# A change to a kernel

A Trainium2 kernel in raw Bass. Each change is traced through the code before it is run; then its result is given, and at the end why.

## The inputs

From the reference program:

~~~python
kernel_name = 'mk_seq_preln_d1_jaxref_r8_7ce3b1'
~~~

The reference program's inputs, by name, type and shape:

~~~text
L0_attn_x: float32 [4, 1024, 128]
L0_attn_Wqkv: float32 [128, 384]
L0_attn_Wout: float32 [128, 128]
L0_ffn_group_centroids: float32 [8, 128]
L0_ffn_expert_centroids: float32 [32, 128]
L0_ffn_bias: float32 [32]
L0_ffn_wg: float32 [32, 128, 256]
L0_ffn_wu: float32 [32, 128, 256]
L0_ffn_wd: float32 [32, 256, 128]
L0_ffn_sg: float32 [128, 256]
L0_ffn_su: float32 [128, 256]
L0_ffn_sd: float32 [256, 128]
~~~

## The kernel

This version passes the check below. Parts that the changes do not touch are left out, as marked.

~~~python
from collections import namedtuple
from contextlib import ExitStack
import concourse.bass as bass
from concourse import mybir
F32 = mybir.dt.float32
F32R = mybir.dt.float32r
BF16 = mybir.dt.bfloat16
U32 = mybir.dt.uint32
ALU = mybir.AluOpType
ACT = mybir.ActivationFunctionType
AX = mybir.AxisListType
P = 128
# ... lines 13 to 17 left out
Q_HI, Q_MID, Q_LO = slice(0, 7, 3), slice(1, 5, 3), slice(2, 3)
K_HI, K_MID, K_LO = slice(0, 3), slice(3, 5), slice(6, 7)
# ... lines 20 to 22 left out
NE, NGR, TOPG, TOPK = 32, 8, 4, 4
# ... lines 24 to 29 left out
def constants(N, T):
    import numpy as np
    cap = max(1, int(N / NE * TOPK * 1.25))
    p = np.arange(P)
    theta = (1.0 / np.float32(10000.0) ** (np.arange(HALF, dtype=np.float32) / np.float32(HALF))).astype(np.float32)
    pos = (np.arange(N) % T).astype(np.float32)
    freq = (pos[:, None] * theta[None, :]).astype(np.float32)
    per_tile = lambda a: a.reshape(N // P, P, HALF).transpose(1, 0, 2).reshape(P, -1)
    pen = np.zeros((P, N // P), np.float32)
    pen[PEN_ROW::STRIP, ::T // P] = NEG
    kb = np.arange(P)[None, :]
    qb = np.arange(WIN)[:, None]
    comb = np.zeros((P, P), np.float32)
    comb[:WIN] = np.where((kb > qb) & (kb <= qb + WIN), 0.0, NEG)
    head_rows = np.zeros((P, H), np.float32)
    for part in range(3):
        head_rows[WIN + part * H:WIN + (part + 1) * H] = np.eye(H)
    fields = {
        "cos": per_tile(np.cos(freq)),
        "sin": per_tile(np.sin(freq)),
        "pen": pen,
        "ident": np.eye(P),
        "before": (p[:, None] < p[None, :]),
        "maskq": np.where((kb > p[:, None] % WIN) & (kb <= p[:, None] % WIN + WIN), 0.0, NEG),
        "comb": comb,
# ... lines 55 to 61 stand in the diff
        where[name] = (at, a.shape[1])
        at += a.shape[1]
    return np.concatenate([np.asarray(a, np.float32) for a in fields.values()], 1), where, cap
def block_kernel(nc, x, w_qkv, w_out, group_c, expert_c, bias, w_g, w_u, w_d, s_g, s_u, s_d, const, out, where, cap):
    BT, T, D = x.shape
    N = BT * T
    NT = N // P
# ... lines 69 to 89 stand in the diff
        def sem(name):
            return ctx.enter_context(nc.semaphore(name))
# ... lines 92 to 98 stand in the diff
            return cst[:, at:at + n]
        cos = field("cos").rearrange("p (t i) -> p t i", i=HALF)
        sin = field("sin").rearrange("p (t i) -> p t i", i=HALF)
# ... lines 102 to 108 stand in the diff
        before_b = sb("before_b", [P, P], BF16)
        ones_b = sb("ones_b", [P, P], BF16)
        maskq_b = sb("maskq_b", [P, P], BF16)
        comb_st = sb("comb_st", [P, H, P], BF16)
        comb_mv = sb("comb_mv", [P, 2, P], BF16)
        cent = sb("cent", [NGR + NE, D])
        cent_sq = sb("cent_sq", [NGR + NE, D])
        cent_n = sb("cent_n", [NGR + NE, 4])
        centT = sb("centT", [P, NGR + NE])
        bias_b = sb("bias_b", [P, NE])
# ... lines 119 to 143 left out
        on = sb("on", [P, 2, D])
        oT = sb("oT", [P, 2, P])
        xfe = sb("xfe", [P, 2, TOPK, ROW])
# ... lines 147 to 157 left out
        ed4 = sb("ed4", [P, 2, TOPK])
        ex4 = sb("ex4", [P, 2, TOPK])
        exs = sb("exs", [P, 2, 1])
        exr = sb("exr", [P, 1])
        oh = sb("oh", [P, TOPK, NE])
        msel = sb("msel", [P, 2, NE], BF16)
        macc = sb("macc", [P, 2, NE], BF16)
        ohp = sb("ohp", [P, TOPK, NE])
        posk = sb("posk", [P, TOPK])
        keep = sb("keep", [P, TOPK])
        slotf = sb("slotf", [P, TOPK])
        slotf2 = sb("slotf2", [P, TOPK])
        sidx = sb("sidx", [P, 2, TOPK], U32)
        sgw = sb("sgw", [P, FF])
        suw = sb("suw", [P, FF])
        sdw = sb("sdw", [P, 2, D])
        wgu = sb("wgu", [P, 2, 2, FF])
        wdn = sb("wdn", [P, 2, 2, D])
        sact = sb("sact", [P, 2, 2, 512])
        fill = sb("fill", [P, ST, ROW])
        xg = sb("xg", [P, 2, ST, ROW])
        wgu_parts = sb("wgu_parts", [P, 2, 2, 2, FF], F32R)
# ... lines 180 to 189 stand in the diff
        v_prev split_hi split_rest split_mid split_lo qkT_done qT_evac kT_evac k_prev p1_scores p1_reduced negm mT_done mT_evac
# ... lines 191 to 204 stand in the diff
        def hold(eng):
            eng.nop(nofuse=True)
        def attention_steps(eng, step):
            FIRST = 6
            LAST = FIRST + (NT - 1 - FIRST) // 2 * 2
            def straight(tau):
                step(tau, *[tile_of((tau - k) // 2, (tau - k) % 2) if 0 <= tau - k < NT else None
                            for k in range(-1, 5)])
            for tau in range(-1, FIRST):
                straight(tau)
            with eng.Fori(0, (LAST - FIRST) // 2) as i:
# ... lines 216 to 218 left out
            for tau in range(LAST, NT + 4):
                straight(tau)
        def lagged_steps(eng, step, count, ahead):
# ... lines 222 to 228 left out
            with eng.Fori(0, (LAST - FIRST) // 2) as i:
# ... lines 230 to 239 left out
        def _(sp):
            sp.dma_start(cst[:, :], const).then_inc(S.const_loaded, 16)
            sp.dma_start(x_all[:, 0:4, :], x_v[:, 0:4, :]).then_inc(S.x_first, 16)
            sp.wait_ge(S.wqkv_loaded, 16)
            sp.dma_start(x_all[:, 4:NT, :], x_v[:, 4:NT, :]).then_inc(S.x_loaded, 16)
            sp.dma_start(sgw[:, :], s_g).then_inc(S.w_loaded, 16)
            sp.dma_start(suw[:, :], s_u).then_inc(S.w_loaded, 16)
            sp.dma_start(sdw[:, :, :], s_d.rearrange("(c p) n -> p c n", c=2)).then_inc(S.w_loaded, 16)
            def load_wgu(e, c):
                sp.dma_start(wgu[:, c, 0], w_g[e]).then_inc(wgu_arrived[c], 16)
                sp.dma_start(wgu[:, c, 1], w_u[e]).then_inc(wgu_arrived[c], 16)
            def load_wdn(e, c):
# ... lines 252 to 263 stand in the diff
            for b in range(2):
                sp.wait_ge(dispatched[b], 16 * TOPK * (NT // 2))
            for e in range(2):
                load_slots(e, e)
            def reload(e, c):
                sp.wait_ge(S.xgT_done, 2 * (e - 1))
                sp.wait_ge(S.ypair_ready, e - 1)
                load_slots(e, c)
                sp.wait_ge(S.wgu_lo, e - 1)
                load_wgu(e, c)
            def reload_down(e, c):
                sp.wait_ge(S.down_done, e - 1)
                load_wdn(e, c)
            reload(2, 0)
            with sp.Fori(0, (NE - 4) // 2) as i:
                for k in (3, 4):
                    reload(2 * i + k, k % 2)
                    reload_down(2 * i + (k - 1), (k - 1) % 2)
            reload(NE - 1, 1)
            reload_down(NE - 2, 0)
# ... lines 284 to 300 stand in the diff
            g.memset(mhalf[:, :], -0.5).then_inc(S.cent_len, 1)
            g.memset(qk[:, :, :, :, :, :], 0.0).then_inc(S.fills, 1)
            g.memset(v_cur[:, :, :, :], 0.0).then_inc(S.fills, 1)
            g.memset(v_mix[:, :, :, :], 0.0).then_inc(S.fills, 1)
            pool.wait_ge(S.fills, 3)
            g.memset(qk[:, :, 0, :, 7, 0:1], 1.0).then_inc(S.fills, 1)
# ... lines 307 to 314 stand in the diff
            pool.wait_ge(S.cent_len, 2)
            g.tensor_tensor(cent_n[:, 2:3], cent_n[:, 1:2], mhalf[0:NGR + NE, 0:1], ALU.pow).then_inc(S.cent_len, 1)
            def step(tau, tn, tf, tp, ts, tw, tr):
                if tf is not None:
                    b = tf.b
                    pool.wait_ge(S.rope_ab, 3 * tf.n + 3)
                    wait(pool, S.split_hi, 2 * (tf.n - 1))
                    wait(pool, S.split_rest, tf.n - 1)
                    g.tensor_tensor(rr[:, b], ra[:, :], rb[:, :], ALU.add).then_inc(S.rope_r, 1)
                if tr is not None:
                    pool.wait_ge(S.xfT_evac, tr.n + 1)
                    hold(pool)
                    g.tensor_copy(xfT_all[:, bass.ts(tr.n, P)], xfT[:, tr.b]).then_inc(S.xfT_kept, 1)
# ... lines 328 to 336 left out
                    g.tensor_tensor(pout[:, c, lo:hi], pin[:, c, lo:hi], mhalf[:, lo:hi], ALU.pow)\
                     .then_inc(S.pow_done, 1)
                if tf is not None:
                    pool.wait_ge(S.split_mid, 2 * tf.n + 2)
                    r = r1[:, :].rearrange("p (w h d) -> p w h d", w=2, h=H)
                    g.tensor_tensor(qk[:, tf.b, 0, :, 2, :], r[:, 0], qk[:, tf.b, 0, :, 4, :], ALU.subtract)\
                     .then_inc(S.split_lo, 1)
                    g.tensor_tensor(qk[:, tf.b, 1, :, 6, :], r[:, 1], qk[:, tf.b, 1, :, 4, :], ALU.subtract)\
                     .then_inc(S.split_lo, 1)
# ... lines 346 to 352 stand in the diff
                        pool.wait_ge(S.filled, 16 * NE)
                    pool.wait_ge(S.slot_ready, tr.n + 1)
# ... lines 355 to 360 stand in the diff
                            out=slots_d, out_offset=bass.IndirectOffsetOnAxis(ap=sidx[:, tr.b, k:k + 1], axis=0),
# ... lines 362 to 395 stand in the diff
            act.dma_start(cent[0:NGR, :], group_c).then_inc(S.cent_loaded, 16)
            act.dma_start(cent[NGR:NGR + NE, :], expert_c).then_inc(S.cent_loaded, 16)
            act.dma_start(wqkv[:, :], w_qkv).then_inc(S.wqkv_loaded, 16)
            act.dma_start(wout[:, :], w_out).then_inc(S.attn_w_loaded, 16)
            act.dma_start(bias_b[:, :], bias.rearrange("(o e) -> o e", o=1).broadcast_to([P, NE]))\
               .then_inc(S.attn_w_loaded, 16)
            act.wait_ge(S.cent_loaded, 32)
            a.activation(cent_sq[:, :], cent[:, :], ACT.Square, accum_out=cent_n[:, 0:1]).then_inc(S.cent_sum, 1)
            act.wait_ge(S.const_loaded, 16)
            a.copy(comb_st[0:WIN], field("comb")[0:WIN].unsqueeze(1).broadcast_to([WIN, H, P])).then_inc(S.comb_cast, 1)
            a.copy(comb_st[WIN:WIN + 3 * H], field("head_rows")[WIN:WIN + 3 * H].unsqueeze(2)
                   .broadcast_to([3 * H, H, P])).then_inc(S.comb_cast, 1)
            def step(tau, tn, tf, tp, ts, tw, tr):
                def high_parts(w):
                    if tf is not None:
# ... lines 411 to 415 left out
                        a.copy(qk[:, tf.b, w, :, (Q_HI, K_HI)[w], :],
                               rr[:, tf.b, w * D:(w + 1) * D].rearrange("p (h d) -> p h d", h=H)
                               .unsqueeze(2).broadcast_to([P, H, 3, DH])).then_inc(S.split_hi, 1)
                def exponentials(u):
                    if ts is not None:
                        wait(act, S.pv_done, ts.n - 1)
                        act.wait_ge(S.p2_scores, NU * ts.n + (u + 1))
                        a.activation(pt[:, ts.b, u], bank[2 + u % 2][:, :], ACT.Exp, scale=QK_SCALE)\
                         .then_inc(S.exp_done, 1)
                if tr is not None:
# ... lines 426 to 428 left out
                    a.copy(xfT[:, tr.b], bank[4][:, 3 * D:3 * D + P]).then_inc(S.xfT_evac, 1)
                if tf is not None:
                    act.wait_ge(S.xnT_done, tf.n + 1)
                    wait(act, S.qkv_done, tf.n - 1)
                    a.copy(xnT[:, tf.b], bank[3][:, 2 * P:3 * P]).then_inc(S.xnT_evac, 1)
                if tp is not None:
# ... lines 435 to 437 left out
                    a.copy(kT[:, tp.b, :, WIN:SPAN], bank[6][:, :].bitcast(BF16).rearrange("p (g t) -> p g t", g=NG))\
                     .then_inc(S.kT_evac, 1)
                if tr is not None:
                    act.wait_ge(S.xf_ready, tr.n + 1)
                    a.copy(xfe[:, tr.b, 1:TOPK, 0:D], xfe[:, tr.b, 0:1, 0:D].broadcast_to([P, TOPK - 1, D]))\
                     .then_inc(S.xf_copied, 1)
                if tw is not None:
                    act.wait_ge(S.oT_done, tw.n + 1)
                    wait(act, S.wout_done, tw.n - 1)
                    a.copy(oT[:, tw.b], bank[3][:, 0:P]).then_inc(S.oT_evac, 1)
# ... lines 448 to 451 left out
                if tr is not None:
                    act.wait_ge(S.route, 12 * tr.n + 10)
                    wait(act, S.gate_done, 2 * (tr.n - 1))
                    a.activation(ex4[:, tr.b], ed4[:, tr.b], ACT.Exp, accum_out=exs[:, tr.b]).then_inc(S.gate_exp, 1)
                exponentials(2)
                exponentials(3)
                if ts is not None:
                    act.wait_ge(S.pv_done, ts.n + 1)
                    wait(act, S.pvT_done, ts.n - 1)
                    a.copy(pvT[:, ts.b], bank[7][:, :]).then_inc(S.pv_evac, 1)
                if tf is not None:
# ... lines 463 to 467 left out
                    a.copy(v_cur[:, b, :, 0:DH], v).then_inc(S.v_evac, 1)
                    a.copy(v_mix[WIN:P, b, :, 0:DH], v[0:WIN]).then_inc(S.v_evac, 1)
                    if not isinstance(tf.n, int) or tf.n:
                        act.wait_ge(S.v_evac, 2 * tf.n)
                        a.copy(v_mix[0:WIN, b, :, 0:DH], v_cur[WIN:P, 1 - b, :, 0:DH]).then_inc(S.v_prev, 1)
                if tp is not None:
                    act.wait_ge(S.mT_done, tp.n + 1)
                    wait(act, S.p2_scores, NU * (tp.n - 1))
                    a.copy(comb_mv[WIN:WIN + 3 * H, tp.b, :], bank[1][:, :].bitcast(BF16)[0:3 * H, 0:P])\
                     .then_inc(S.mT_evac, 1)
                if tf is not None:
                    wait(act, S.p2_scores, NU * (tf.n - 1))
                    act.wait_ge(S.qkT_done, 2 * tf.n + 1)
                    a.copy(qT[:, tf.b], bank[5][:, :].bitcast(BF16).rearrange("p (g t) -> p g t", g=NG))\
# ... lines 482 to 489 left out
            shared_steps(shared_step, 0, SHARED_EARLY)
            def expert_step(en, e, ed):
                def silu(ch):
                    for h in range(2):
                        act.wait_ge(S.gu_done, 8 * e.n + (4 * ch + 2 * h + 1))
                        a.activation(hact[:, e.b, h, ch * CH:(ch + 1) * CH], bank[2 + h][:, 0:CH], ACT.Silu)\
                         .then_inc(S.h_act, 1)
                if en is not None:
                    act.wait_ge(wgu_arrived[en.b], 32 * (en.half + 1))
                    wait(act, S.gu_done, 8 * (en.n - 1))
                    a.copy(wgu_parts[:, en.b, 0], wgu[:, en.b]).then_inc(S.wgu_hi, 1)
                if e is not None:
                    wait(act, S.down_done, e.n - 1)
                    silu(0)
# ... lines 504 to 521 stand in the diff
            pe.wait_ge(S.casts, 7)
            pe.wait_ge(S.wqkv_loaded, 16)
            pe.wait_ge(S.attn_w_loaded, 16 * 2)
            def step(tau, tn, tf, tp, ts, tw, tr):
                def first_scores(u):
                    s, g4 = u % NS, u // NS * 4
                    bk = bank[u % 2]
                    wait(pe, S.p1_reduced, NU * tp.n + (u - 1) if not isinstance(tp.n, int) or tp.n else u - 1)
                    if u == 1:
                        wait(pe, S.mT_evac, tp.n)
                    mm(bk[:, :].rearrange("p (c j) -> p c j", c=4), ident_b[:, :],
                       maskq_b[:, :].unsqueeze(1).broadcast_to([P, 4, P]), start=True, stop=False,
                       skip_group_check=True)
                    rows = slice(STRIP * s, STRIP * (s + 1))
# ... lines 536 to 542 left out
                def second_scores(u):
# ... lines 544 to 549 left out
                    rows = slice(STRIP * s, STRIP * (s + 1))
# ... lines 551 to 578 left out
                if tr is not None:
                    pe.wait_ge(S.xf_ready, tr.n + 1)
                    pe.wait_ge(S.v_evac, min(2 * (tr.n + 4), 2 * NT) if isinstance(tr.n, int) else 2 * (tr.n + 4))
                    nc.tensor.transpose(bank[4][:, 3 * D:3 * D + P], xfe[:, tr.b, 0, 0:D], ident[:, :])\
# ... lines 583 to 590 left out
                if tr is not None:
                    pe.wait_ge(S.xfT_evac, tr.n + 1)
                    pe.wait_ge(S.pv_evac, min(tr.n + 2, NT) if isinstance(tr.n, int) else tr.n + 2)
# ... lines 594 to 647 left out
                if tr is not None:
                    pe.wait_ge(S.sel_ready, tr.n + 1)
                    wait(pe, S.acc_ready, tr.n)
                    pe.wait_ge(S.kT_evac, min(tr.n + 4, NT) if isinstance(tr.n, int) else tr.n + 4)
# ... lines 652 to 661 left out
                if tp is not None:
                    pe.wait_ge(S.p1_reduced, NU * tp.n + NU)
                    pe.wait_ge(S.negm, 4 * tp.n + 4)
                    hold(pe)
# ... lines 666 to 679 left out
            pe.wait_ge(S.mT_evac, NT)
            pe.wait_ge(S.v_evac, 2 * NT)
            pe.wait_ge(S.pos_read, NT)
            pe.wait_ge(S.xfT_kept, NT)
            pe.wait_ge(S.x1_ready, NT)
            def shared_step(m, md):
                if m is not None:
                    for h in range(2):
                        cols = slice(h * P, (h + 1) * P)
                        wait(pe, S.sh_act, 2 * m.n + (h - 1) if not isinstance(m.n, int) or m.n else 0)
                        mm(bank[h][:, :], sgw[:, cols], xfT_all[:, bass.ts(m.n, 512)], start=True, stop=True)\
                          .then_inc(S.sh_gu, 1)
                        wait(pe, S.sh_mul, 2 * m.n + (h - 1) if not isinstance(m.n, int) or m.n else 0)
                        mm(bank[2 + h][:, :], suw[:, cols], xfT_all[:, bass.ts(m.n, 512)], start=True, stop=True)\
                          .then_inc(S.sh_gu, 1)
                if md is not None:
                    pe.wait_ge(S.sh_mul, 2 * md.n + 2)
                    wait(pe, S.sh_added, md.n - 1)
                    for j in range(4):
                        for h in range(2):
                            last = mm(bank[4 + md.b][:, j * D:(j + 1) * D], sact[:, md.b, h, j * P:(j + 1) * P],
                                      sdw[:, h, :], start=(h == 0), stop=(h == 1))
                    last.then_inc(S.sh_down, 1)
            shared_steps(shared_step, 0, SHARED_EARLY)
            pe.wait_ge(S.sh_added, SHARED_EARLY)
            def expert_step(en, e, ed):
                def gate_up(ch):
                    for h in range(2):
                        for w in range(2):
                            wait(pe, (S.h_act, S.h_mul)[w],
                                 4 * e.n + (2 * ch + h - 1) if not isinstance(e.n, int) or e.n else 2 * ch + h - 1)
                            for wp, xp in ((0, 0), (0, 1), (1, 0)):
                                last = mm(bank[2 + 2 * w + h][:, 0:CH],
                                          wgu_parts[:, e.b, wp, w, h * P:(h + 1) * P],
                                          xgT_parts[:, e.b, xp, ch * CH:(ch + 1) * CH],
                                          start=(wp + xp == 0), stop=(wp == 1))
                            last.then_inc(S.gu_done, 1)
                if en is not None:
                    pe.wait_ge(xg_arrived[en.b], 16 * (en.half + 1))
                    wait(pe, S.xgT_lo, 2 * en.n)
                    for j in range(ST):
                        tt = nc.tensor.transpose(bank[j // 4][:, j % 4 * P:(j % 4 + 1) * P], xg[:, en.b, j, 0:D],
                                                 ident[:, :])
                        if j == 3 or j == ST - 1:
                            tt.then_inc(S.xgT_done, 1)
                if e is not None:
                    pe.wait_ge(S.wgu_hi, e.n + 1)
                    pe.wait_ge(S.wgu_lo, e.n + 1)
                    pe.wait_ge(S.xgT_lo, 2 * e.n + 2)
                    gate_up(0)
# ... lines 730 to 736 stand in the diff
                                      hact[:, ed.b, h, j * P:(j + 1) * P], wdn[:, ed.b, h, :],
                                      start=(h == 0), stop=(h == 1))
                    last.then_inc(S.down_done, 1)
                if e is not None:
                    gate_up(1)
            lagged_steps(pe, expert_step, NE, True)
            pe.wait_ge(S.h_act, 4 * NE)
            pe.wait_ge(S.h_mul, 4 * NE)
            shared_steps(shared_step, SHARED_EARLY, N // 512)
        @block.vector
        def _(dve):
# ... lines 748 to 750 left out
            dve.wait_ge(S.const_loaded, 16)
            casts = [
                v.tensor_copy(ident_b[:, :], ident),
                v.tensor_copy(before_b[:, :], field("before")),
                v.tensor_copy(maskq_b[:, :], field("maskq")),
                v.tensor_copy(comb_mv[0:WIN], field("eye2")[0:WIN].unsqueeze(1).broadcast_to([WIN, 2, P])),
                v.tensor_copy(kT[:, 0, :, 0:WIN], pen[:, 0:1].unsqueeze(2).broadcast_to([P, NG, WIN])),
# ... lines 758 to 761 left out
            def step(tau, tn, tf, tp, ts, tw, tr):
# ... lines 763 to 770 left out
                row = lambda t: x_all[:, bass.ds(t.n, 1), :].rearrange("p o d -> p (o d)")
# ... lines 772 to 776 left out
                def over_sums():
                    dve.wait_ge(S.recip, tw.n + 1)
                    wait(dve, S.oT_done, tw.n - 1)
                    v.tensor_tensor(on[:, tw.b].rearrange("p (h d) -> p h d", h=H), pv[:, :, 0:DH],
                                    rec[:, :].unsqueeze(2).broadcast_to([P, H, DH]), ALU.mult).then_inc(S.onorm, 1)
                def add_attention():
                    dve.wait_ge(S.wout_done, tw.n + 1)
                    v.tensor_tensor(row(tw), row(tw), bank[3][:, P:2 * P], ALU.add).then_inc(S.x1_ready, 1)
                def second_stats():
                    dve.wait_ge(S.x1_ready, tw.n + 1)
                    hold(dve)
                    v.bn_stats(st2[:, :], row(tw)).then_inc(S.ln2, 1)
                def second_mean():
                    dve.wait_ge(S.ln2, 6 * tw.n + 1)
                    hold(dve)
                    v.bn_aggr(mv2[:, tw.b], st2[:, :]).then_inc(S.ln2, 1)
                def second_var():
                    dve.wait_ge(S.ln2, 6 * tw.n + 2)
                    v.tensor_scalar(pin[:, tw.b, 1:2], mv2[:, tw.b, 1:2], EPS, None, ALU.add).then_inc(S.ln2, 1)
# ... lines 796 to 798 left out
                def length_b():
                    dve.wait_ge(S.ln2, 6 * tw.n + 4)
                    v.tensor_scalar(ve[:, 1:2], ve[:, 0:1], mv2[:, tw.b, 1:2], float(D), ALU.mult, ALU.mult)\
# ... lines 802 to 805 left out
                def second_norm():
                    dve.wait_ge(S.pow_done, tau + 2)
                    wait(dve, dispatched[tw.b], 16 * TOPK * tw.half)
                    wait(dve, S.xfT_done, tw.n - 1)
                    v.tensor_scalar(xfe[:, tw.b, 0, 0:D], row(tw),
                                    mv2[:, tw.b, 0:1], pout[:, tw.b, 1:2], ALU.subtract, ALU.mult)\
# ... lines 812 to 816 left out
                def first_mean():
                    dve.wait_ge(S.ln1, 3 * tn.n + 1)
                    hold(dve)
                    v.bn_aggr(mv1[:, tn.b], st1[:, :]).then_inc(S.ln1, 1)
                def first_var():
                    dve.wait_ge(S.ln1, 3 * tn.n + 2)
                    v.tensor_scalar(pin[:, tn.b, 0:1], mv1[:, tn.b, 1:2], EPS, None, ALU.add).then_inc(S.ln1, 1)
                def first_norm():
                    dve.wait_ge(S.pow_done, tau + 2)
                    wait(dve, S.xnT_done, tn.n - 1)
                    v.tensor_scalar(xn[:, tn.b], row(tn), mv1[:, tn.b, 0:1], pout[:, tn.b, 0:1], ALU.subtract,
                                    ALU.mult).then_inc(S.xn_ready, 1)
                def rotate(part):
                    z = bank[4][:, 0:2 * D].rearrange("p (h c i) -> p h c i", c=2, i=HALF)
                    zb = rb[:, :].rearrange("p (h c i) -> p h c i", c=2, i=HALF)
                    ct = cos[:, bass.ds(tf.n, 1), :].broadcast_to([P, 4 * H, HALF])
                    stn = sin[:, bass.ds(tf.n, 1), :].broadcast_to([P, 2 * H, HALF])
                    if part == 0:
                        dve.wait_ge(S.qkv_done, tf.n + 1)
                        wait(dve, S.rope_r, tf.n)
                        v.tensor_tensor(ra[:, :].rearrange("p (m i) -> p m i", i=HALF),
                                        bank[4][:, 0:2 * D].rearrange("p (m i) -> p m i", i=HALF), ct,
                                        ALU.mult).then_inc(S.rope_ab, 1)
                    elif part == 1:
                        v.scalar_tensor_tensor(zb[:, :, 0], z[:, :, 1], -1.0, stn, ALU.mult, ALU.mult)\
                         .then_inc(S.rope_ab, 1)
                    else:
                        v.tensor_tensor(zb[:, :, 1], z[:, :, 0], stn, ALU.mult).then_inc(S.rope_ab, 1)
# ... lines 845 to 851 left out
                def middle(w):
                    dve.wait_ge(S.split_rest, tf.n + 1)
                    src = r1[:, w * D:(w + 1) * D].rearrange("p (h d) -> p h d", h=H)
                    v.tensor_copy(qk[:, tf.b, w, :, (Q_MID, K_MID)[w], :],
                                  src.unsqueeze(2).broadcast_to([P, H, 2, DH])).then_inc(S.split_mid, 1)
                def earlier_keys():
                    if not isinstance(tp.n, int) or tp.n:
                        dve.wait_ge(S.kT_evac, tp.n)
                        wait(dve, S.p2_scores, NU * (tp.n - 1))
                        v.tensor_scalar(kT[:, tp.b, :, 0:WIN], kT[:, 1 - tp.b, :, P:SPAN],
                                        pen[:, bass.ds(tp.n, 1)], None, ALU.add).then_inc(S.k_prev, 1)
# ... lines 863 to 868 left out
                def minus_hi():
                    dve.wait_ge(S.p1_reduced, NU * tp.n + NU)
                    wait(dve, S.mT_done, tp.n - 1)
                    v.tensor_scalar(mp[:, tp.b, 0], mx[:, tp.b], -1.0, None, ALU.mult).then_inc(S.negm, 1)
                def minus_rest():
                    dve.wait_ge(S.negm, 4 * tp.n + 1)
                    v.scalar_tensor_tensor(nm[:, :], mx[:, tp.b], -1.0, mp[:, tp.b, 0], ALU.mult,
# ... lines 876 to 882 left out
                def scores():
                    dve.wait_ge(S.router_done, tr.n + 1)
                    v.tensor_scalar(sc[:, :], bank[7][:, 0:NGR + NE], pout[:, tr.b, 2:3], None, ALU.mult)\
                     .then_inc(S.sc_ready, 1)
                def groups_a():
# ... lines 888 to 890 left out
                    v.tensor_tensor(es[:, :], sc[:, NGR:NGR + NE], bias_b[:, :], ALU.add).then_inc(S.route, 1)
                    v.max(gm8[:, :], sc[:, 0:NGR]).then_inc(S.route, 1)
                def groups_b():
                    dve.wait_ge(S.route, R * tr.n + 2)
                    hold(dve)
                    v.max_index(gi8[:, :], gm8[:, :], sc[:, 0:NGR]).then_inc(S.route, 1)
                def groups_c():
                    dve.wait_ge(S.route, R * tr.n + 3)
                    v.tensor_tensor(geq[:, :, :], numbers[:, 0:NGR].unsqueeze(2).broadcast_to([P, NGR, TOPG]),
                                    gi8[:, 0:TOPG].unsqueeze(1).broadcast_to([P, NGR, TOPG]), ALU.is_equal)\
                     .then_inc(S.route, 1)
                def groups_d():
                    dve.wait_ge(S.route, R * tr.n + 4)
                    v.tensor_reduce(gsel[:, :], geq[:, :, :], AX.X, ALU.add).then_inc(S.route, 1)
                def masked_a():
                    dve.wait_ge(S.route, R * tr.n + 5)
                    v.tensor_scalar(gpen[:, :], gsel[:, :], 1e9, -1e9, ALU.mult, ALU.add).then_inc(S.route, 1)
                    v.tensor_tensor(by_group(es2[:, :]), by_group(es[:, :]),
                                    gsel[:, :].unsqueeze(2).broadcast_to([P, NGR, EPG]), ALU.mult)\
                     .then_inc(S.route, 1)
                def masked_b():
                    dve.wait_ge(S.route, R * tr.n + 7)
                    v.tensor_tensor(by_group(es[:, :]), by_group(es2[:, :]),
                                    gpen[:, :].unsqueeze(2).broadcast_to([P, NGR, EPG]), ALU.add)\
                     .then_inc(S.route, 1)
                def experts_a():
                    dve.wait_ge(S.route, R * tr.n + 8)
                    hold(dve)
                    v.max(em8[:, :], es[:, :]).then_inc(S.route, 1)
                def experts_b():
                    dve.wait_ge(S.route, R * tr.n + 9)
                    wait(dve, S.gate_exp, tr.n - 1)
                    hold(dve)
                    v.tensor_scalar(ed4[:, tr.b], em8[:, 0:TOPK], em8[:, 0:1], None, ALU.subtract)\
                     .then_inc(S.route, 1)
                    v.max_index(ei8[:, :], em8[:, :], es[:, :]).then_inc(S.route, 1)
                def marks_a():
                    dve.wait_ge(S.route, R * tr.n + 11)
                    v.tensor_tensor(oh[:, :, :], numbers.unsqueeze(1).broadcast_to([P, TOPK, NE]),
                                    ei8[:, 0:TOPK].unsqueeze(2).broadcast_to([P, TOPK, NE]), ALU.is_equal)\
                     .then_inc(S.route, 1)
                def marks_b():
                    dve.wait_ge(S.route, R * tr.n + 12)
                    wait(dve, S.pos_done, tr.n - 1)
                    with nc.allow_low_precision("marks are 0 or 1"):
                        v.tensor_reduce(msel[:, tr.b], oh[:, :, :].rearrange("p k e -> p e k"), AX.X, ALU.add)\
                         .then_inc(S.sel_ready, 1)
                def totals():
                    dve.wait_ge(S.pos_done, tr.n + 1)
                    v.tensor_tensor(macc[:, 1 - tr.b], macc[:, tr.b], msel[:, tr.b], ALU.add).then_inc(S.acc_ready, 1)
                def positions_a():
                    dve.wait_ge(S.pos_done, tr.n + 1)
                    v.tensor_tensor(ohp[:, :, :], oh[:, :, :],
                                    bank[6][:, P:P + NE].unsqueeze(1).broadcast_to([P, TOPK, NE]), ALU.mult)\
                     .then_inc(S.pos_read, 1)
                def positions_b():
                    dve.wait_ge(S.pos_read, tr.n + 1)
                    v.tensor_reduce(posk[:, :], ohp[:, :, :], AX.X, ALU.add).then_inc(S.slots, 1)
                def slots_a():
                    dve.wait_ge(S.slots, 4 * tr.n + 1)
                    v.tensor_scalar(keep[:, :], posk[:, :], float(cap), None, ALU.is_lt).then_inc(S.slots, 1)
                    v.scalar_tensor_tensor(slotf[:, :], ei8[:, 0:TOPK], float(cap), posk[:, :], ALU.mult,
                                           ALU.add).then_inc(S.slots, 1)
                def slots_b():
                    dve.wait_ge(S.slots, 4 * tr.n + 3)
                    v.scalar_tensor_tensor(slotf2[:, :], keep[:, :], -OOB, slotf[:, :], ALU.mult, ALU.add)\
                     .then_inc(S.slots, 1)
                def slots_c():
                    dve.wait_ge(S.slots, 4 * tr.n + 4)
                    wait(dve, dispatched[tr.b], 16 * TOPK * tr.half)
                    v.tensor_scalar(sidx[:, tr.b], slotf2[:, :], OOB, None, ALU.add).then_inc(S.slot_ready, 1)
                def gates_a():
                    dve.wait_ge(S.gate_exp, tr.n + 1)
# ... lines 964 to 971 stand in the diff
                at(tw, weight_sums)
                at(tn, first_stats)
                at(tw, over_sums)
                at(tp, earlier_keys)
                at(tn, first_mean)
                at(tr, scores)
                at(tr, groups_a)
                at(tn, first_var)
                at(tr, groups_b)
# ... lines 981 to 1019 left out
                if isinstance(tau, int) and tau == 0:
                    dve.wait_ge(S.cent_len, 3)
                    v.tensor_scalar(cent_sq[:, :], cent[:, :], cent_n[:, 2:3], None, ALU.mult).then_inc(S.cent_unit, 1)
# ... lines 1023 to 1025 left out
            def shared_step(m, md):
                if m is not None:
                    for h in range(2):
                        dve.wait_ge(S.sh_act, 2 * m.n + (h + 1))
                        dve.wait_ge(S.sh_gu, 4 * m.n + (2 * h + 2))
                        v.tensor_tensor(sact[:, m.b, h], sact[:, m.b, h], bank[2 + h][:, :], ALU.mult)\
                         .then_inc(S.sh_mul, 1)
                if md is not None:
                    dve.wait_ge(S.sh_down, md.n + 1)
                    xs = x_all[:, bass.ds(4 * md.n, 4), :]
# ... lines 1036 to 1056 stand in the diff
                        dve.wait_ge(S.h_act, 4 * e.n + (2 * ch + h + 1))
                        dve.wait_ge(S.gu_done, 8 * e.n + (4 * ch + 2 * h + 2))
                        hs = hact[:, e.b, h, ch * CH:(ch + 1) * CH]
                        v.tensor_tensor(hs, hs, bank[4 + h][:, 0:CH], ALU.mult).then_inc(S.h_mul, 1)
# ... lines 1061 to 1071 stand in the diff
                    for q, (bk, at, to) in enumerate(halves):
                        dve.wait_ge(S.xgT_done, 2 * en.n + (q + 1))
                        v.tensor_copy(hi[:, at:to], bk[:, 0:to - at]).then_inc(S.xgT_hi, 1)
                    for q, (bk, at, to) in enumerate(halves):
                        dve.wait_ge(S.xgT_hi, 2 * en.n + (q + 1))
                        v.tensor_tensor(lo[:, at:to], bk[:, 0:to - at], hi[:, at:to].bitcast(F32), ALU.subtract)\
                         .then_inc(S.xgT_lo, 1)
                if e is not None:
                    times_up(0)
                if en is not None:
                    dve.wait_ge(S.wgu_hi, en.n + 1)
                    v.tensor_tensor(wgu_parts[:, en.b, 1], wgu[:, en.b], wgu_parts[:, en.b, 0].bitcast(F32),
# ... lines 1084 to 1104 stand in the diff
    import numpy as _np
    import concourse.bacc as _bacc
    from concourse import mybir as _mybir
    from concourse.bass_utils import run_bass_kernel_spmd as _run
    nc = _bacc.Bacc("TRN2", target_bir_lowering=False, num_devices=1)
    arrays, args = {}, []
    for name in _INS:
        a = _np.ascontiguousarray(inputs[name])
        arrays[f"in_{name}_dram"] = a
        args.append(nc.dram_tensor(f"in_{name}_dram", a.shape, _mybir.dt.from_np(a.dtype), kind="ExternalInput").ap())
    shape = inputs["L0_attn_x"].shape
    const, where, cap = constants(shape[0] * shape[1], shape[1])
    arrays["constants_dram"] = const
    args.append(nc.dram_tensor("constants_dram", const.shape, _mybir.dt.float32, kind="ExternalInput").ap())
    args.append(nc.dram_tensor("out_0_dram", shape, _mybir.dt.float32, kind="ExternalOutput").ap())
    block_kernel(nc, *args, where, cap)
    r = _run(nc, [arrays], core_ids=[0])
    return r.results[0]["out_0_dram"]
~~~

## The check

Each version is built for the chip and then run in the instruction-level simulator with its race detector on. The run must end, and the outputs must be finite and agree with the reference within bounds. A version can fail by a data race, a semaphore race, a deadlock, NaN or inf, wrong values, a read of memory that it has not written, or a refusal by the build. The simulator fills memory that was never written with NaN and refuses most reads of bytes that still belong to an earlier tile.

## Change 1, to the kernel above

~~~diff
--- before.py
+++ after.py
@@ -55,7 +55,8 @@
         "head_rows": head_rows,
         "eye2": np.concatenate([np.eye(P)[:, :WIN], np.eye(P)[:, :WIN]], 1),
         "numbers": np.tile(np.arange(NE), (P, 1)),
-        "pair": ((np.arange(N // P)[None, :, None] * P + p[:, None, None]) * TOPK + np.arange(TOPK)).reshape(P, -1),
+        "token": p[:, None] * (N // P) + np.arange(N // P)[None, :],
+        "spare": N + p[:, None],
     }
     at, where = 0, {}
     for name, a in fields.items():
@@ -69,21 +70,21 @@
     NSLOT = NE * cap
     ST = cap // P
     SPAN = P + WIN
-    ROW = D + 1
+    ROW = D + 2
     OOB = float(1 << 20)
     QK_SCALE = float(DH) ** -0.5
     CH = cap // 2
     SHARED_EARLY = 2
-    NR = 8
-    CSTEPS = 5
-    COMB_EARLY = 4 * (N // 512 - SHARED_EARLY - 2)
+    NACC, NCH = 2, 4
+    TCH = NT // NCH
+    ZEROS = NACC * (NCH + 1)
     assert D == P and cap % P == 0 and NT % 2 == 0 and H * DH == D
     x_v = x.rearrange("b (t p) d -> p (b t) d", p=P)
     out_v = out.rearrange("b (t p) d -> p (b t) d", p=P)
     slots_d = nc.dram_tensor("expert_slots", [NSLOT, ROW], F32, kind="Internal").ap()
-    pairs_d = nc.dram_tensor("pair_results", [N * TOPK, D], F32, kind="Internal").ap()
+    sums_d = [nc.dram_tensor(f"token_sums{a}", [N + P, D], F32, kind="Internal").ap() for a in range(NACC)]
     slots_v = slots_d.rearrange("(e p j) c -> e p (j c)", p=P, j=ST)
-    pairs_v = pairs_d.rearrange("(t p k) d -> t p (k d)", p=P, k=TOPK)
+    sums_v = [d[0:N, :].rearrange("(p q t) d -> p q (t d)", p=P, q=NCH) for d in sums_d]
     with ExitStack() as ctx:
         def sb(name, shape, dt=F32):
             return ctx.enter_context(nc.sbuf_tensor(name, shape, dt))
@@ -92,7 +93,6 @@
         bank = [ctx.enter_context(nc.psum_tensor(f"bank{i}", [P, 512], F32)) for i in range(8)]
         x_all = sb("x_all", [P, NT, D])
         xfT_all = sb("xfT_all", [P, N])
-        gates = sb("gates", [P, NT, TOPK])
         cst = sb("cst", [P, const.shape[1]])
         def field(name):
             at, n = where[name]
@@ -102,7 +102,8 @@
         pen = field("pen")
         ident = field("ident")
         numbers = field("numbers")
-        pair = field("pair").rearrange("p (t k) -> p t k", k=TOPK)
+        token = field("token")
+        spare = field("spare")
         wqkv = sb("wqkv", [P, 3 * D])
         wout = sb("wout", [P, D])
         ident_b = sb("ident_b", [P, P], BF16)
@@ -180,10 +181,9 @@
         xgT_parts = sb("xgT_parts", [P, 2, 2, cap], F32R)
         hact = sb("hact", [P, 2, 2, cap])
         yout = sb("yout", [P, 2, ST, D])
-        ypair = sb("ypair", [P, 2, ST])
+        ypair = sb("ypair", [P, 2, ST, 2])
         yidx = sb("yidx", [P, 2, ST], U32)
-        rload = sb("rload", [P, NR, TOPK, D])
-        gates_late = sb("gates_late", [P, NR, 2])
+        sums = sb("sums", [P, NCH, NACC, TCH, D])
         names = """const_loaded x_first x_loaded wqkv_loaded attn_w_loaded w_loaded cent_loaded fill_done zero_done filled zeroed
         cent_sum cent_len cent_unit centT_done centT_evac casts comb_cast fills
         ln1 ln2 pow_done xn_ready xnT_done xnT_evac qkv_done rope_ab rope_r v_evac
@@ -191,14 +191,14 @@
         p2_scores exp_done pv_done pv_evac pvT_done recip onorm oT_done oT_evac wout_done x1_ready xf_ready xf_copied xfe_id
         xfT_done xfT_evac xfT_kept router_done sc_ready route gate_exp gate_done sel_ready acc_ready pos_done
         pos_read slots slot_ready sh_gu sh_act sh_mul sh_down sh_added
-        xgT_done xgT_hi xgT_lo wgu_hi wgu_lo gu_done h_act h_mul down_done y_evac ypair_ready yidx_ready late_gates late_gated late_sum comb_step stored""".split()
+        xgT_done xgT_hi xgT_lo wgu_hi wgu_lo gu_done h_act h_mul down_done y_evac ypair_ready yidx_ready comb_step stored""".split()
         S = namedtuple("Semaphores", names)(*[sem(n) for n in names])
         dispatched = [sem(f"dispatched{b}") for b in range(2)]
         wgu_arrived = [sem(f"wgu_arrived{b}") for b in range(2)]
         wdn_arrived = [sem(f"wdn_arrived{b}") for b in range(2)]
         xg_arrived = [sem(f"xg_arrived{b}") for b in range(2)]
         y_sent = [sem(f"y_sent{b}") for b in range(2)]
-        r_arrived = [sem(f"r_arrived{b}") for b in range(NR // 2)]
+        r_arrived = [sem(f"r_arrived{q}") for q in range(NCH)]
         def wait(eng, s, value):
             if not (isinstance(value, int) and value < 1):
                 eng.wait_ge(s, value)
@@ -252,12 +252,14 @@
                 sp.dma_start(wdn[:, c], w_d[e].rearrange("(h p) n -> p h n", p=P)).then_inc(wdn_arrived[c], 16)
             def load_slots(e, c):
                 sp.dma_start(xg[:, c].rearrange("p j c -> p (j c)"), slots_v[e]).then_inc(xg_arrived[c], 16)
-            sp.wait_ge(S.fill_done, 2)
+            sp.wait_ge(S.fill_done, 3)
             with sp.Fori(0, NE) as e:
                 sp.dma_start(slots_v[e], fill[:, :, :].rearrange("p j c -> p (j c)")).then_inc(S.filled, 16)
             sp.wait_ge(S.zero_done, 1)
-            with sp.Fori(0, NT) as t:
-                sp.dma_start(pairs_v[t], rload[:, 0].rearrange("p k d -> p (k d)")).then_inc(S.zeroed, 16)
+            for a in range(NACC):
+                for q in range(NCH):
+                    sp.dma_start(sums_v[a][:, q, :], sums[:, 0, 0].rearrange("p t d -> p (t d)")).then_inc(S.zeroed, 16)
+                sp.dma_start(sums_d[a][N:N + P, :], sums[:, 0, 0, 0, :]).then_inc(S.zeroed, 16)
             for e in range(2):
                 load_wgu(e, e)
                 load_wdn(e, e)
@@ -284,17 +286,11 @@
             reload_down(NE - 1, 1)
             for b in range(2):
                 sp.wait_ge(y_sent[b], 16 * ST * (NE // 2))
-            sp.wait_ge(S.zeroed, 16 * NT)
-            pairs_in = pairs_d.rearrange("(t p k) d -> p t (k d)", p=P, k=TOPK)
-            def load_results(q, c):
-                sp.dma_start(rload[:, 2 * c:2 * c + 2].rearrange("p t k d -> p t (k d)"),
-                             pairs_in[:, bass.ds(2 * q, 2), :]).then_inc(r_arrived[c], 16)
-            for c in range(NR // 2):
-                load_results(c, c)
-            with sp.Fori(0, NT // NR - 1) as i:
-                for c in range(NR // 2):
-                    sp.wait_ge(S.comb_step, CSTEPS * ((NR // 2) * i + (c + 1)))
-                    load_results((NR // 2) * i + (NR // 2 + c), c)
+            sp.wait_ge(S.zeroed, 16 * ZEROS)
+            for q in range(NCH):
+                for a in range(NACC):
+                    sp.dma_start(sums[:, q, a].rearrange("p t d -> p (t d)"), sums_v[a][:, q, :])\
+                      .then_inc(r_arrived[q], 16)
         @block.gpsimd
         def _(pool):
             g = nc.gpsimd
@@ -307,8 +303,10 @@
             g.memset(v_cur[:, :, :, DH:DH + 1], 1.0).then_inc(S.fills, 1)
             g.memset(v_mix[:, :, :, DH:DH + 1], 1.0).then_inc(S.fills, 1)
             g.memset(fill[:, :, 0:D], 0.0).then_inc(S.fill_done, 1)
-            g.memset(fill[:, :, D:ROW], OOB).then_inc(S.fill_done, 1)
-            g.memset(rload[:, 0], 0.0).then_inc(S.zero_done, 1)
+            g.memset(fill[:, :, D + 1:ROW], 0.0).then_inc(S.fill_done, 1)
+            g.memset(sums[:, 0, 0], 0.0).then_inc(S.zero_done, 1)
+            pool.wait_ge(S.const_loaded, 16)
+            g.tensor_copy(fill[:, :, D:D + 1], spare.unsqueeze(1).broadcast_to([P, ST, 1])).then_inc(S.fill_done, 1)
             pool.wait_ge(S.cent_sum, 1)
             pool.wait_ge(S.cent_len, 1)
             g.tensor_scalar(cent_n[:, 1:2], cent_n[:, 0:1], 1e-24, None, ALU.max).then_inc(S.cent_len, 1)
@@ -346,7 +344,8 @@
                 if tw is not None:
                     wait(pool, dispatched[tw.b], 16 * TOPK * tw.half)
                     hold(pool)
-                    g.tensor_copy(xfe[:, tw.b, :, D:ROW], pair[:, bass.ds(tw.n, 1), :].rearrange("p o k -> p k o"))\
+                    g.tensor_copy(xfe[:, tw.b, :, D:D + 1],
+                                  token[:, bass.ds(tw.n, 1)].unsqueeze(1).broadcast_to([P, TOPK, 1]))\
                      .then_inc(S.xfe_id, 1)
                 if tr is not None:
                     if isinstance(tr.n, int) and tr.n == 0:
@@ -355,6 +354,7 @@
                     pool.wait_ge(S.xfe_id, tr.n + 1)
                     pool.wait_ge(S.xf_ready, tr.n + 1)
                     pool.wait_ge(S.xf_copied, tr.n + 1)
+                    pool.wait_ge(S.gate_done, 2 * tr.n + 2)
                     hold(pool)
                     for k in range(TOPK):
                         g.indirect_dma_start(
@@ -362,34 +362,18 @@
                             in_=xfe[:, tr.b, k, :], in_offset=None, bounds_check=NSLOT - 1,
                             oob_is_err=False).then_inc(dispatched[tr.b], 16)
             attention_steps(pool, step)
-            pool.wait_ge(S.zeroed, 16 * NT)
+            pool.wait_ge(S.zeroed, 16 * ZEROS)
             with pool.Fori(0, NE // 2) as i:
                 for c in range(2):
                     e = 2 * i + c
                     pool.wait_ge(S.yidx_ready, e + 1)
-                    pool.wait_ge(S.y_evac, 2 * e + 2)
-                    hold(pool)
                     for j in range(ST):
+                        pool.wait_ge(S.y_evac, ST * e + (j + 1))
+                        hold(pool)
                         g.indirect_dma_start(
-                            out=pairs_d, out_offset=bass.IndirectOffsetOnAxis(ap=yidx[:, c, j:j + 1], axis=0),
-                            in_=yout[:, c, j, :], in_offset=None, bounds_check=N * TOPK - 1,
-                            oob_is_err=False).then_inc(y_sent[c], 16)
-            pool.wait_ge(S.gate_done, 2 * NT)
-            with pool.Fori(0, NT // NR) as i:
-                for c in range(NR // 2):
-                    q = (NR // 2) * i + c
-                    tiles = slice(2 * c, 2 * c + 2)
-                    g.tensor_copy(gates_late[:, tiles, :], gates[:, bass.ds(2 * q, 2), 2:TOPK])\
-                     .then_inc(S.late_gates, 1)
-                    pool.wait_ge(r_arrived[c], 16 * (i + 1))
-                    pool.wait_ge(S.late_gates, q + 1)
-                    hold(pool)
-                    g.tensor_tensor(rload[:, tiles, 2:TOPK, :], rload[:, tiles, 2:TOPK, :],
-                                    gates_late[:, tiles, :].unsqueeze(3).broadcast_to([P, 2, 2, D]), ALU.mult)\
-                     .then_inc(S.late_gated, 1)
-                    pool.wait_ge(S.late_gated, q + 1)
-                    g.tensor_tensor(rload[:, tiles, 2, :], rload[:, tiles, 2, :], rload[:, tiles, 3, :], ALU.add)\
-                     .then_inc(S.late_sum, 1)
+                            out=sums_d[c], out_offset=bass.IndirectOffsetOnAxis(ap=yidx[:, c, j:j + 1], axis=0),
+                            in_=yout[:, c, j, :], in_offset=None, bounds_check=N + P - 1,
+                            oob_is_err=True, compute_op=ALU.add).then_inc(y_sent[c], 16)
         @block.scalar
         def _(act):
             a = nc.scalar
@@ -504,18 +488,20 @@
                 if ed is not None:
                     act.wait_ge(S.down_done, ed.n + 1)
                     wait(act, y_sent[ed.b], 16 * ST * ed.half)
-                    a.copy(yout[:, ed.b, 0:4], bank[6][:, :].rearrange("p (j d) -> p j d", d=D))\
-                     .then_inc(S.y_evac, 1)
-                    a.copy(yout[:, ed.b, 4:ST], bank[7][:, 0:D].rearrange("p (j d) -> p j d", d=D))\
-                     .then_inc(S.y_evac, 1)
+                    act.wait_ge(S.ypair_ready, ed.n + 1)
+                    hold(act)
+                    for j in range(ST):
+                        a.activation(yout[:, ed.b, j], bank[6 + j // 4][:, j % 4 * D:(j % 4 + 1) * D], ACT.Copy,
+                                     scale=ypair[:, ed.b, j, 1:2]).then_inc(S.y_evac, 1)
                 if e is not None:
                     silu(1)
             lagged_steps(act, expert_step, NE, True)
             shared_steps(shared_step, SHARED_EARLY, N // 512)
-            with act.Fori(0, NT // 2) as i:
-                act.wait_ge(S.comb_step, CSTEPS * (i + 1))
-                act.dma_start(out_v[:, bass.ds(2 * i, 2), :], x_all[:, bass.ds(2 * i, 2), :]).then_inc(S.stored, 16)
-            act.wait_ge(S.stored, 16 * NT // 2)
+            for q in range(NCH):
+                act.wait_ge(S.comb_step, 2 * q + 2)
+                act.dma_start(out_v[:, TCH * q:TCH * (q + 1), :], x_all[:, TCH * q:TCH * (q + 1), :])\
+                   .then_inc(S.stored, 16)
+            act.wait_ge(S.stored, 16 * NCH)
         @block.tensor
         def _(pe):
             mm = nc.tensor.matmul
@@ -730,7 +716,7 @@
                 if ed is not None:
                     pe.wait_ge(wdn_arrived[ed.b], 16 * (ed.half + 1))
                     pe.wait_ge(S.h_mul, 4 * ed.n + 4)
-                    wait(pe, S.y_evac, 2 * ed.n)
+                    wait(pe, S.y_evac, ST * ed.n)
                     for j in range(ST):
                         for h in range(2):
                             last = mm(bank[6 + j // 4][:, j % 4 * D:(j % 4 + 1) * D],
@@ -964,8 +950,8 @@
                     v.reciprocal(exr[:, :], exs[:, tr.b]).then_inc(S.gate_done, 1)
                 def gates_b():
                     dve.wait_ge(S.gate_done, 2 * tr.n + 1)
-                    v.scalar_tensor_tensor(gates[:, bass.ds(tr.n, 1), :].rearrange("p o k -> p (o k)"), ex4[:, tr.b],
-                                           exr[:, :], keep[:, :], ALU.mult, ALU.mult).then_inc(S.gate_done, 1)
+                    v.tensor_scalar(xfe[:, tr.b, :, D + 1], ex4[:, tr.b], exr[:, :], None, ALU.mult)\
+                     .then_inc(S.gate_done, 1)
                 def at(tile, operation, *args):
                     if tile is not None:
                         operation(*args)
@@ -1036,21 +1022,14 @@
                     v.tensor_tensor(xs, xs, bank[4 + md.b][:, :].rearrange("p (t d) -> p t d", d=D), ALU.add)\
                      .then_inc(S.sh_added, 1)
             shared_steps(shared_step, 0, SHARED_EARLY)
-            def combine(q, c, turn):
-                dve.wait_ge(r_arrived[c], 16 * (turn + 1))
-                for k in range(2):
-                    for h in range(2):
-                        t = 2 * q + h
-                        xt = x_all[:, bass.ds(t, 1), :].rearrange("p o d -> p (o d)")
-                        if k:
-                            dve.wait_ge(S.comb_step, CSTEPS * q + (h + 1))
-                        gk = gates[:, bass.ds(t, 1), k:k + 1].rearrange("p o k -> p (o k)")
-                        v.scalar_tensor_tensor(xt, rload[:, 2 * c + h, k], gk, xt, ALU.mult, ALU.add)\
-                         .then_inc(S.comb_step, 1)
-                dve.wait_ge(S.comb_step, CSTEPS * q + 4)
-                dve.wait_ge(S.late_sum, q + 1)
-                xp = x_all[:, bass.ds(2 * q, 2), :]
-                v.tensor_tensor(xp, xp, rload[:, 2 * c:2 * c + 2, 2], ALU.add).then_inc(S.comb_step, 1)
+            def combine(q):
+                dve.wait_ge(r_arrived[q], 16 * NACC)
+                dve.wait_ge(S.sh_added, 2 * q + 2)
+                xs = x_all[:, TCH * q:TCH * (q + 1), :]
+                for a in range(NACC):
+                    if a:
+                        dve.wait_ge(S.comb_step, NACC * q + a)
+                    v.tensor_tensor(xs, xs, sums[:, q, a], ALU.add).then_inc(S.comb_step, 1)
             def expert_step(en, e, ed):
                 def times_up(ch):
                     for h in range(2):
@@ -1061,11 +1040,9 @@
                 if ed is not None:
                     dve.wait_ge(S.ypair_ready, ed.n + 1)
                     wait(dve, y_sent[ed.b], 16 * ST * ed.half)
-                    v.tensor_copy(yidx[:, ed.b], ypair[:, ed.b]).then_inc(S.yidx_ready, 1)
+                    v.tensor_copy(yidx[:, ed.b], ypair[:, ed.b, :, 0]).then_inc(S.yidx_ready, 1)
                 if en is not None:
                     dve.wait_ge(xg_arrived[en.b], 16 * (en.half + 1))
-                    wait(dve, S.yidx_ready, en.n - 1)
-                    v.tensor_copy(ypair[:, en.b], xg[:, en.b, :, D]).then_inc(S.ypair_ready, 1)
                     wait(dve, S.gu_done, 8 * (en.n - 1))
                     hi, lo = xgT_parts[:, en.b, 0], xgT_parts[:, en.b, 1]
                     halves = ((bank[0], 0, 4 * P), (bank[1], 4 * P, cap))
@@ -1084,21 +1061,17 @@
                                     ALU.subtract).then_inc(S.wgu_lo, 1)
                 if e is not None:
                     times_up(1)
+                if en is not None:
+                    wait(dve, S.yidx_ready, en.n - 1)
+                    wait(dve, S.y_evac, ST * (en.n - 1))
+                    v.tensor_copy(ypair[:, en.b], xg[:, en.b, :, D:ROW]).then_inc(S.ypair_ready, 1)
             lagged_steps(dve, expert_step, NE, True)
             def shared_and_combine(m, md):
                 shared_step(m, md)
-                if md is not None and md.n > SHARED_EARLY and md.n < N // 512 - 1:
-                    q = 2 * (md.n - SHARED_EARLY - 1)
-                    dve.wait_ge(S.sh_added, md.n)
-                    combine(q, q % (NR // 2), q // (NR // 2))
-                    combine(q + 1, (q + 1) % (NR // 2), (q + 1) // (NR // 2))
+                if md is not None and md.n % 2:
+                    combine(md.n // 2)
+            combine(0)
             shared_steps(shared_and_combine, SHARED_EARLY, N // 512)
-            dve.wait_ge(S.sh_added, N // 512)
-            for q in range(COMB_EARLY // 2, NR):
-                combine(q, q % (NR // 2), q // (NR // 2))
-            with dve.Fori(0, NT // NR - 2) as i:
-                for c in range(NR // 2):
-                    combine((NR // 2) * i + (NR + c), c, i + 2)
 _INS = ["L0_attn_x", "L0_attn_Wqkv", "L0_attn_Wout", "L0_ffn_group_centroids", "L0_ffn_expert_centroids",
         "L0_ffn_bias", "L0_ffn_wg", "L0_ffn_wu", "L0_ffn_wd", "L0_ffn_sg", "L0_ffn_su", "L0_ffn_sd"]
 def kernel(**inputs):
~~~

### Trace

1. Hunks in order.
 - Constants: `pair` becomes `token` [128, NT] and `spare` [128, 1].
 - Sizes: ROW becomes D+2. NACC, NCH, TCH and ZEROS are new. `pairs_d` becomes two `sums_d`, each [N+P, D].
 - SBUF: `gates`, `rload` and `gates_late` go. `sums` arrives and `ypair` gains a last axis of 2.
 - Semaphores: the late ones go, and `r_arrived` is per q.
 - SP: `fill_done` 3, a new zeroing pass, new result loads.
 - Pool: fills, id copy, a gate wait before dispatch, accumulating scatter; late gating removed.
 - Act: scaled evacuation in ST pieces and four stores.
 - PE: the `y_evac` count.
 - DVE: gate into `xfe`, combine per q, `ypair` copy moved to the end of the step.

2. Sizes. ST = 5 (0:4 in bank 6, one piece in bank 7) gives cap 640, N 4096, NT 32, TCH 8, ZEROS 10. `sums` takes 4·2·8·128·4 = 32768 B per partition. `rload` returned 16384, `gates` 512, `gates_late` 64 and the constants 380. The wider rows add about 130, so growth is near 15.6 KB. The total cannot be formed because allocations are left out. The large printed buffers come to roughly 130 KB against about 208 KB usable, so nothing printed points to overflow.

3. Row mapping. `token` is p·32 + t. `sums_v` splits rows as `(p q t)`, so row p·32 + q·8 + t lands in `sums[p, q, a, t]`. This is added to `x_all[:, 8q:8q+8]`, whose tile is 8q+t. p=3, t=17 gives row 113, q=2, t=1, tile 17. All values are exact in fp32.

4. Is every column of `fill` written? 0:D and D+1 are memset, and D is copied from `spare` after `pool.wait_ge(S.const_loaded, 16)`. Three increments meet `sp.wait_ge(S.fill_done, 3)`. SP issued the constant load earlier, so no cycle forms.

5. Zeroing. `sums[:, 0, 0]` is [P, 1024]. Eight chunk DMAs plus two spare-row DMAs give 160 = 16·ZEROS. Pool waits 160 before accumulating, and SP waits 160 before reloading `sums[:, 0, 0]`. Every DRAM row is therefore initialised, and the write-after-read on the SBUF source is closed.

6. Dispatch rows. The id goes to column D after `dispatched[tw.b]`. The gate goes to column D+1 in `gates_b`. Could an old dispatch of that buffer still be reading? `second_norm` for the same tile ran earlier on DVE with `wait(dve, dispatched[tw.b], 16 * TOPK * tw.half)`. Pool now also waits `gate_done` 2n+2: reciprocal, then the product, so the column is written before the DMA reads it. Dropping `keep` from the gate is harmless, since `slotf2` sends such pairs out of bounds and they are never stored. The call site of `gates_b` is left out; its waits printed here (`gate_done`, `gate_exp`) need no later dispatch.

7. `ypair` moved. For en = s, DVE writes buffer s%2 after `yidx_ready` ≥ s−1 and `y_evac` ≥ 5(s−1), so experts 0..s−2 have finished with it. For s = 0 and 1 these waits vanish. At s = 2 they ask for 1 and 5, and at s = 31 for 30 and 150. Does `xg` survive until the moved read? SP's reload of expert e waits `ypair_ready` ≥ e−1, which covers e−2 in the same buffer.

8. Does the moved wait deadlock? Taking e = s−1 and ed = s−2, the printed naming, Act evacuates s−2 before `silu(1)`. That needs `down_done` s−1, `ypair_ready` s−1 from DVE's step s−2, and the scatters of s−4. PE's down products need `h_mul` from step s−1 and `y_evac` 5(s−2). None needs the end of DVE step s. SP's `reload(k)` needs the end of step k−2, and PE reaches that with weights already loaded. The lines of `lagged_steps` are left out; the counts form no cycle.

9. Act evacuation. The input is a PSUM slice, the output `yout[:, ed.b, j]`, and the scale a [P, 1] SBUF operand. The Trainium skill's ScalarE page allows a per-partition scale pointer and PSUM operands. Each increments `y_evac`, so Pool's `ST * e + (j + 1)` names piece j exactly. PE's `ST * ed.n` protects banks 6 and 7.

10. Accumulating scatter. Can two experts add to one token at once in the same accumulator? Experts of equal parity share `sums_d[c]`. Act writes `yout` for e only after `y_sent[c]` ≥ 80·half, so every scatter of e−2 has landed. Opposite parity uses the other tensor. Within one expert a token appears once, so its real rows are distinct across the five DMAs.

11. Spare rows differ: `fill` repeats N+p for all five j. An expert with several empty slots in partition p issues two or more adds to row N+p with no wait between them. The Trainium skill's DMA page warns that an accumulate can lose another in-flight write, so these rows are genuinely unordered. What is at stake? Empty slots carry zero input and zero gate, so 0 is added to 0, and `sums_v` covers only `d[0:N, :]`, so those rows are never loaded into `sums`. No result can change. Whether the detector reports overlapping accumulates on one Pool queue is not settled by the code, so this stays a live B risk.

12. Bounds: the largest index is 4096+127 = N+P−1, so `oob_is_err=True` is not tripped.

13. Combine. SP loads after both `y_sent` reach 1280. Each `r_arrived[q]` gets two DMAs, 32 = 16·NACC. `combine(0)` follows shared blocks 0 and 1 with `sh_added` ≥ 2. Odd md 3, 5, 7 call q = 1, 2, 3 with waits 4, 6, 8. `comb_step` runs 1..8, the second add waits 2q+1, and Act stores at 2q+2. Stored is 64 = 16·NCH. `combine(0)` depends on shared blocks 0 and 1 and on expert work, which do not need late shared steps.

14. Weighing. Counts, addresses and buffer reuse close. The riskiest new access is the accumulating scatter: `wait(act, y_sent[ed.b], 16 * ST * ed.half)` closes it for every token row, while the spare rows remain open among the five j. If anything fails, a reported race there would be first. The forecast is a pass, with moderate confidence.

Verdict before the run: it passes the check (chance of passing: 60 in 100).

### Result

The version failed with a data race.

~~~text
RaceCondition: Single-core race (core 0)
READ(token_sums0) without proper synchronization with prior op WRITE(token_sums0) that updates y_sent0 to 16, but this READ only waited on y_sent0 >= 0. Both are SDMA packets (numbered per (queue, engine) ring, over the whole run, in the order their producers registered them): prior is packet #128 on SWDGE queue 0 (qPoolDynamic) engine 2; current is packet #129 on SWDGE queue 0 (qPoolDynamic) engine 2: same ring (engine 2), but no packet from #128 up to (not including) #129 carries DMB, and a bit on the later packet itself orders nothing before it. Remedy: DMB on the earlier packet (or one bet [cut]
Prior Instruction I-653 :  PL DMACopy out=[dt.float32@token_sums0_set:[[128, 4224], [1, 128]]] in=[dt.float32@yout_set:[[1280, 128], [1, 128]], dt.uint32@yidx_set:[[10, 128], [1, 1]], R[Pool_val_4223_651]] queue=qPoolDynamic mode=Copy oob_is_err=True cce_op=AluOpType.add single_packet=False ant_dge_precooked=False  update:S[y_sent0]+=16
Current Instruction I-660 :  PL DMACopy out=[dt.float32@token_sums0_set:[[128, 4224], [1, 128]]] in=[dt.float32@yout_set+128:[[1280, 128], [1, 128]], dt.uint32@yidx_set+1:[[10, 128], [1, 1]], R[Pool_val_4223_658]] queue=qPoolDynamic mode=Copy oob_is_err=True cce_op=AluOpType.add single_packet=False ant_dge_precooked=False  update:S[y_sent0]+=16
~~~

## Trying a fix

Step 11 names it: I-653 and I-660 are Pool's accumulates for j = 0 and 1 into `token_sums0`, both able to name spare row N+p. I-660 waited only on `y_sent0 >= 0`, while I-653 raises it to 16. Every later j must wait for its predecessor.

~~~diff
--- before.py
+++ after.py
@@ -369,4 +369,6 @@
                     pool.wait_ge(S.yidx_ready, e + 1)
                     for j in range(ST):
+                        if j:
+                            pool.wait_ge(y_sent[c], 16 * (ST * i + j))
                         pool.wait_ge(S.y_evac, ST * e + (j + 1))
                         hold(pool)
~~~

Before piece j, the same parity has issued ST·i+j scatters, so the wait asks for their full total and the next read follows every landed write. Piece 0 stays covered by Act's `y_sent` wait before `yout`. Pool waits only on DMAs it has already issued, so no cycle forms, and no space is added. What remains is a fault elsewhere in the large change that this race hid, such as a left-out call order. Chance of passing: 82 in 100.

The patched version passed the check.

The run confirms that waiting on each earlier scatter ends the report; it was not run on a chip. It does not show which rows met: the report's `out=` names all 4224 rows of `token_sums0`, and the shared spare rows are drawn from the code. The patch cures the fault but adds more order than needed: an expert's token rows are distinct, yet its five scatters no longer overlap. "Every later j must wait for its predecessor" is too strong, since a spare row of its own for each j would remove the overlap too. Whether the check accepts that form is not shown here.

## Why change 1 failed

The deciding rule is on the Trainium skill's DMA page: an accumulate reads its destination and writes it later, and nothing holds the bytes in between. Sharing a ring does not help, because a read after an earlier write is not ordered there.

Before the change no filler row was ever written. Its id was `OOB`, beyond the bound `N * TOPK - 1`, and `oob_is_err=False` dropped it; the scatter was also a plain write. On a chip a lost update would lose only a zero added to a row outside `d[0:N, :]`, which is never loaded into `sums`.

The trace in hindsight. Step 11 found the fault exactly: "two or more adds to row N+p with no wait between them". The error is in its close and in step 14, which forecast a pass and called the detector's verdict unsettled. The check is stated to run with its race detector on and to fail a version by a data race; it makes no exception for bytes nobody reads. Once step 11 had established unordered read-modify-writes on one row, a forecast of failure by a data race followed.

Step 11 also left the condition open ("An expert with several empty slots"). The code settles it, with N = 4096 borne out by the report's 4224 rows: 32·640 = 20480 slots meet at most 4096·4 = 16384 pairs, so at least 4096 slots are empty, and some expert has at least 128 of them. Positions are taken as consecutive ranks within an expert (the product that makes them is left out), so its empty slots are its last ones, and the `(e p j)` split puts neighbouring slots in one partition under different j.

Step 10's argument for token rows holds.

To carry over. When a change adds accumulating DMAs that can be in flight together, check that padding rows as well as real rows get distinct destinations across those DMAs, or that a semaphore wait separates them. A harmless value does not make an unordered overlap pass a race detector.
